# A change to a kernel

A Trainium2 kernel in raw Bass. Each change is traced through the code before it is run; then its result is given, and at the end why.

## The inputs

From the reference program:

~~~python
kernel_name = 'mk_xattn_ffn_d4_seqx_r8_e30cd0'
~~~

The reference program's inputs, by name, type and shape:

~~~text
x: float32 [4, 256, 128]
ctx_1024: float32 [4, 1601, 128]
mask_SxS2_fk1: float32 [256, 1601]
mask_1x1xSxS2_ik0: int32 [1, 1, 256, 1601]
L0_xattn_Wq: float32 [128, 128]
L0_xattn_bq: float32 [128]
L0_xattn_Wk: float32 [128, 128]
L0_xattn_bk: float32 [128]
L0_xattn_Wv: float32 [128, 128]
L0_xattn_bv: float32 [128]
L0_xattn_Wo: float32 [128, 128]
L0_xattn_bo: float32 [128]
L0_ffn_w_gate: float32 [512, 128]
L0_ffn_w_up: float32 [512, 128]
L0_ffn_w_down: float32 [128, 512]
L1_xattn_Wk: float32 [128, 128]
L1_xattn_Wv: float32 [128, 128]
L1_xattn_bv: float32 [128]
L1_xattn_Wq: float32 [128, 128]
L1_xattn_bq: float32 [128]
L1_xattn_Wo: float32 [128, 128]
L1_xattn_bo: float32 [128]
L1_ffn_ln1_w: float32 [128]
L1_ffn_ln1_b: float32 [128]
L1_ffn_w_qkv: float32 [128, 384]
L1_ffn_w_proj: float32 [128, 128]
L1_ffn_ln2_w: float32 [128]
L1_ffn_ln2_b: float32 [128]
L1_ffn_gate_w: float32 [128, 8]
L1_ffn_gate_b: float32 [8]
L1_ffn_w1: float32 [8, 128, 512]
L1_ffn_w2: float32 [8, 512, 128]
L2_xattn_w_q: float32 [128, 1024]
L2_xattn_w_k: float32 [128, 1024]
L2_xattn_w_v: float32 [128, 1024]
L2_xattn_w_o: float32 [1024, 128]
L2_ffn_clip_x: float32 [1]
L2_ffn_clip_down: float32 [1]
L2_ffn_w_gate: float32 [352, 128]
L2_ffn_w_up: float32 [352, 128]
L2_ffn_w_down: float32 [128, 352]
L3_xattn_Wq: float32 [128, 128]
L3_xattn_bq: float32 [128]
L3_xattn_Wk: float32 [128, 128]
L3_xattn_bk: float32 [128]
L3_xattn_Wv: float32 [128, 128]
L3_xattn_bv: float32 [128]
L3_xattn_Wo: float32 [128, 128]
L3_xattn_bo: float32 [128]
L3_ffn_U1: float32 [128, 32]
L3_ffn_V1: float32 [32, 512]
L3_ffn_b1: float32 [512]
L3_ffn_U2: float32 [512, 32]
L3_ffn_V2: float32 [32, 128]
L3_ffn_b2: float32 [128]
~~~

## The kernel

This version passes the check below. Parts that the changes do not touch are left out, as marked.

~~~python
from contextlib import ExitStack
import numpy as np
import concourse.bass as bass
from concourse import mybir
F32 = mybir.dt.float32
BF16 = mybir.dt.bfloat16
I32 = mybir.dt.int32
ALU = mybir.AluOpType
ACT = mybir.ActivationFunctionType
X = mybir.AxisListType.X
P = 128
D = 128
B, S, SC = 4, 256, 1601
TT = B * S // P
KT = (SC + P - 1) // P
SCP = KT * P
HEADS = 16
# ... lines 18 to 24 left out
EXPERTS, HID = 8, 512
# ... lines 26 to 29 left out
def pipelined(eng, total, unroll, lag, step, peel=1):
    for v in range(min(peel, total // unroll)):
        for k in range(unroll):
            step(v, k)
    if total > unroll * peel:
        with eng.Fori(peel, total // unroll) as v:
            for k in range(unroll):
                step(v, k)
    for i in range(total, total + lag):
        step(i // unroll, i % unroll)
class Link:
    def __init__(self, eng, sem, per_step=0):
        self.eng, self.sem, self.per_step = eng, sem, per_step
        self.base, self.n = 0, 0
    def at(self, t):
        self.base, self.n = t * self.per_step, 0
# ... lines 46 to 49 left out
class Core:
    def __init__(self, nc, ctx, inp):
        self.nc, self.ctx, self.inp = nc, ctx, inp
        self.sems = []
        self.x = self.sb(ctx, "x", [P, TT, D], F32)
        self.xn = self.sb(ctx, "xn", [P, TT, D], F32)
        self.xnT = self.sb(ctx, "xnT", [P, B * S], F32)
        self.ctxT = self.sb(ctx, "ctxT", [P, B, SCP], F32)
        self.ident = self.sb(ctx, "ident", [P, P], F32)
        self.identb = self.sb(ctx, "identb", [P, P], BF16)
        self.ones = self.sb(ctx, "ones", [P, P], F32)
        self.eps = self.sb(ctx, "eps", [P, 1], F32)
        self.bank = [ctx.enter_context(nc.psum_tensor(f"bank{i}", [P, 512], F32)) for i in range(4)]
        self.wide = [ctx.enter_context(nc.psum_tensor(f"wide{i}", [P, 1024], F32)) for i in range(2)]
        self.bank += [w[:, 512 * i:512 * (i + 1)] for w in self.wide for i in range(2)]
    def sb(self, ctx, name, shape, dt):
        return ctx.enter_context(self.nc.sbuf_tensor(name, shape, dt))
    def sem(self, name):
        self.sems.append(self.nc.alloc_semaphore(name=name))
        return self.sems[-1]
# ... lines 70 to 75 left out
    loaded, made = core.sem("start_loaded"), core.sem("start_made")
    with nc.Block() as block:
        @block.sync
        def _(sp):
            sp.dma_start(core.x[:, :, :], core.inp["x"].rearrange("(t p) d -> p t d", p=P)).then_inc(loaded, 16)
            sp.dma_start(core.ident[:, :], core.inp["ident"]).then_inc(loaded, 16)
            sp.wait_ge(loaded, 16 * 2)
        @block.vector
        def _(dve):
            dve.memset(core.ones[:, :], 1.0)
            dve.memset(core.eps[:, :], LN_EPS)
            dve.wait_ge(loaded, 16 * 2)
            dve.tensor_copy(core.identb[:, :], core.ident[:, :]).then_inc(made, 1)
            dve.wait_ge(made, 1)
def layernorm_stage(core, name, src, dst, dstT=None, affine=None, loads=(), ahead=()):
    nc = core.nc
    loaded, affine_in = core.sem(name + "_loaded"), core.sem(name + "_affine_in")
    chain, dev_ready, dev_done = core.sem(name + "_chain"), core.sem(name + "_var"), core.sem(name + "_std")
    normed, turned, copied = core.sem(name + "_normed"), core.sem(name + "_turned"), core.sem(name + "_copied")
# ... lines 95 to 101 left out
        block = ctx.enter_context(nc.Block())
        @block.sync
        def _(sp):
            n = 0
            if affine:
                for i in range(2):
                    sp.dma_start(wb[:, i, :], affine[i].partition_broadcast(P)).then_inc(affine_in, 16)
            for tile, dram in loads:
                sp.dma_start(tile, dram).then_inc(loaded, 16)
                n += 1
            for tile, dram, sem in ahead:
                sp.dma_start(tile, dram).then_inc(sem, 16)
            if n:
                sp.wait_ge(loaded, 16 * n)
        @block.scalar
        def _(act):
            act.wait_ge(dev_ready, 1)
            act.activation(std[:, :], var[:, :], ACT.Sqrt).then_inc(dev_done, 1)
            if dstT is not None:
                act.wait_ge(turned, 1)
                act.activation(dstT[:, 0:512], core.bank[0][:, :], ACT.Copy).then_inc(copied, 1)
        @block.tensor
        def _(pe):
            if dstT is not None:
                for t in range(TT):
                    pe.wait_ge(normed, t + 1)
                    ins = pe.transpose(core.bank[t // 4][:, (t % 4) * P:(t % 4 + 1) * P], dst[:, t, :], core.ident[:, :])
                    if t % 4 == 3:
                        ins.then_inc(turned, 1)
# ... lines 131 to 187 left out
        block = ctx.enter_context(nc.Block())
        kbank, vbank, qbank = core.bank[0:2], core.bank[2:4], core.bank[4:6]
        @block.sync
        def _(sp):
            if from_ctx:
                def load(v, k):
                    if isinstance(v, int) and 2 * v + k >= nb:
                        return
                    if not isinstance(v, int) or v > 0:
                        sp.wait_ge(v_ready, ng * (2 * v + k - 1))
                    sp.dma_start(ctxb[:, k, :], core.inp["ctxT"][:, 2 * v + k, :]).then_inc(ctx_in[k], 16)
                pipelined(sp, nb, 2, 0, load)
            for tile, dram in late_loads:
                sp.dma_start(tile, dram).then_inc(late, 16)
            if late_loads:
                sp.wait_ge(late, 16 * len(late_loads))
# ... lines 204 to 312 left out
def attention_stage(core, name, acc, wo, heads, dh, nk, load_operands, dmas, load_values, scores_rhs, lhs, vtile, mask):
    nc = core.nc
    units, kts = B * heads, (nk + P - 1) // P
    tiles = 2 * units
    UN = 8
    RING = UN // 2
    EXP, TURN, RECIP, PV, OUT, ACC = 1, 3, 3, 4, 5, 6
# ... lines 320 to 325 left out
    loaded = [core.sem(f"{name}_loaded{i}") for i in range(RING)]
# ... lines 327 to 330 left out
     acc_done, setup, passed) = (core.sem(f"{name}_{s}") for s in names)
    turned_out = [core.sem(f"{name}_turned_out{i}") for i in range(2)]
    s_bank, t_bank, u_bank, o_bank = core.bank[0:4], core.bank[4:6], core.bank[6], core.bank[7]
    with ExitStack() as ctx:
# ... lines 335 to 342 left out
        block = ctx.enter_context(nc.Block())
        def live(v, k, lag):
            return not isinstance(v, int) or 0 <= UN * v + k - lag < tiles
# ... lines 346 to 353 left out
        def _(sp):
            def step(v, k):
                u = RING * v + k
                if not isinstance(v, int) or v > 0:
                    sp.wait_ge(scores_ready, nch * (2 * u - 6))
                load_operands(sp, *place(u), k, loaded[k])
                if not isinstance(v, int) or v > 0:
                    sp.wait_ge(pv_done, 2 * u - 6)
                load_values(sp, *place(u), k, v_loaded[k])
            pipelined(sp, units, RING, 0, step)
        @block.tensor
        def _(pe):
            def score_chunk(v, k, c):
# ... lines 367 to 372 left out
                at, w = chunks[c]
                pe.matmul(s_bank[c][:, 0:w], lhs(k // 2, k % 2), scores_rhs(k // 2, b, at, w),
                          start=True, stop=True).then_inc(scores_ready, 1)
            def turn_group(v, k, g):
                t = UN * v + k - TURN
                kt, m = groups[g]
                bank, before = turns(v, k, g)
# ... lines 380 to 388 left out
            def value_group(v, k, g):
                t, c = UN * v + k - PV, (k - PV) // 2
                bank, before = turns(v, k - PV + TURN, g)
# ... lines 392 to 450 left out
        def _(dve):
# ... lines 452 to 455 left out
            def maxima(v, k, cs):
                t = UN * v + k
                for c in cs:
                    at, w = chunks[c]
# ... lines 460 to 493 left out
def bias_stage(core, name, acc, bv, wo_t, bo):
    nc = core.nc
    spread, mixed, added = core.sem(name + "_spread"), core.sem(name + "_mixed"), core.sem(name + "_added")
    with ExitStack() as ctx:
        bvb = core.sb(ctx, name + "_bvb", [P, P], F32)
        row = core.sb(ctx, name + "_row", [P, D], F32)
        block = ctx.enter_context(nc.Block())
        @block.tensor
        def _(pe):
            pe.wait_ge(spread, 1)
            pe.matmul(core.bank[0][:, 0:D], bvb[:, :], wo_t, start=True, stop=True).then_inc(mixed, 1)
        @block.vector
        def _(dve):
            dve.tensor_scalar(bvb[:, :], core.ones[:, :], bv, None, ALU.mult).then_inc(spread, 1)
            dve.wait_ge(mixed, 1)
            dve.tensor_tensor(row[:, :], core.bank[0][:, 0:D], bo, ALU.add).then_inc(added, 1)
            dve.wait_ge(added, 1)
            dve.tensor_tensor(acc[:, :, :], acc[:, :, :], row[:, :].unsqueeze(1).broadcast_to([P, TT, D]),
                              ALU.add).then_inc(added, 1)
            dve.wait_ge(added, 2)
def wide_project_stage(core, name, heads, dh, wq_blocks, wk_blocks, bq, scale, wv, qk_parts, v_rows):
# ... lines 515 to 522 left out
    w_in = [core.sem(f"{name}_w_in{i}") for i in range(2)]
# ... lines 524 to 526 left out
    with ExitStack() as ctx:
# ... lines 528 to 533 left out
        block = ctx.enter_context(nc.Block())
# ... lines 535 to 572 left out
        def _(pe):
# ... lines 574 to 592 left out
            def values(v, k):
# ... lines 594 to 596 left out
                for kt in range(KT):
                    for c, (at, w) in enumerate(halves):
# ... lines 599 to 601 left out
                        pe.matmul(vbank[(KT * nh * k + n) % 2][:, 0:w], ctxb[:, k, kt * P:(kt + 1) * P],
                                  wv[:, at:at + w], start=True, stop=True).then_inc(v_ready, 1)
            pipelined(pe, B, 2, 0, values)
        @block.scalar
        def _(act):
            def queries(v, k):
                m = 2 * v + k
                if not isinstance(v, int) or v > 0:
                    act.wait_ge(qk_stored[k], 16 * v)
                for j in range(per):
                    for c in range(2):
                        act.wait_ge(qk_ready, 2 * per * m + 2 * j + c + 1)
                        act.activation(qk[:, k, j, c * 512:(c + 1) * 512], qkbank[c][:, :], ACT.Copy).then_inc(qk_evac, 1)
            over_blocks(act, queries)
# ... lines 616 to 638 left out
def ffn0_stage(core, w):
# ... lines 640 to 644 left out
     added) = (core.sem("ffn0_" + s) for s in names)
    with ExitStack() as ctx:
# ... lines 647 to 664 left out
        block = ctx.enter_context(nc.Block())
        g_bank, u_bank, t_bank, d_bank = core.bank[0:2], core.bank[2:4], core.bank[4:6], core.bank[6:8]
        tb = [t_bank[i][:, :].bitcast(BF16) for i in range(2)]
        def live(v, k, lag):
            return not isinstance(v, int) or 0 <= 2 * v + k - lag < TT
        def early(v, k, lag, n):
            return isinstance(v, int) and 2 * v + k - lag < n
        @block.tensor
        def _(pe):
            pe.wait_ge(wc, 1)
            pe.matmul(g_bank[0][:, 0:3], core.ones[:, :], part[:, :], start=True, stop=True).then_inc(sums_ready, 1)
# ... lines 676 to 680 left out
            def step(v, k):
                t = 2 * v + k
                if live(v, k, 0):
# ... lines 684 to 686 left out
                    pe.matmul(u_bank[k][:, :], xqT[:, bass.ts(t, P)], wq[:, 1, :], start=True, stop=True).then_inc(gu_ready, 1)
                if live(v, k, 1):
# ... lines 689 to 701 left out
                    ins.then_inc(down_ready, 1)
            pipelined(pe, TT, 2, 1, step, peel=2)
        @block.scalar
        def _(act):
# ... lines 706 to 708 left out
            def step(v, k):
                t = 2 * v + k
                if live(v, k, 0):
# ... lines 712 to 714 left out
                    act.activation(gs[:, k, :], g_bank[k][:, :], ACT.Silu, scale=fgu[:, 0, bass.ts(t, 1)]).then_inc(silu_done, 1)
                if live(v, k, 1):
                    j = 1 - k
                    act.wait_ge(h_turned, t)
                    if not early(v, k, 1, 2):
                        act.wait_ge(down_ready, t - 2)
# ... lines 721 to 723 left out
        def _(dve):
# ... lines 725 to 750 left out
            def step(v, k):
                t = 2 * v + k
                if live(v, k, 0):
# ... lines 754 to 762 left out
                    dve.tensor_scalar(hf[:, k:k + 1], ham[:, k:k + 1], mean[:, 2:3], None, ALU.mult)
                    hl(dve.tensor_scalar(hsc[:, k:k + 1], hsc[:, k:k + 1], 127.0, None, ALU.mult))
                    hl(dve.tensor_scalar(hs[:, k, :], hs[:, k, :], hsc[:, k:k + 1], ROUND, ALU.mult, ALU.add))
                    if not early(v, k, 0, 2):
                        dve.wait_ge(h_turned, t - 1)
                    dve.tensor_scalar(hq[:, k, :], hs[:, k, :], ROUND, 127.0, ALU.subtract, ALU.min).then_inc(h_quantized, 1)
                if live(v, k, 1):
                    j = 1 - k
                    dve.wait_ge(down_ready, t)
# ... lines 772 to 848 stand in the diff
            link(dve.tensor_reduce(best[:, :], lg[:, :, :], X, ALU.max))
# ... lines 850 to 872 stand in the diff
             "exp_done", "gu_ready", "silu_done", "gu_read", "down_ready", "scaled", "out_turned", "w_copied", "xq_ready")
    (chain, w_quantized, w_turned, w_ready, col_ready, col_turned, top_ready, top_spread, exp_done, gu_ready,
     silu_done, gu_read, down_ready, scaled, out_turned, w_copied, xq_ready) = (core.sem("ffn2_" + s) for s in names)
    top_done = core.sem("ffn2_top_done")
    N = B * S
    NC = len(FF2_CHUNKS)
    with ExitStack() as ctx:
        sb = lambda n, shape, dt: core.sb(ctx, "ffn2_" + n, shape, dt)
# ... lines 881 to 900 left out
        block = ctx.enter_context(nc.Block())
        bank = core.bank
# ... lines 903 to 908 left out
        def _(pe):
# ... lines 910 to 915 left out
            for r in range(2):
                pe.wait_ge(col_ready, r + 1)
                pe.transpose(bank[7][0:1, 0:P], col[:, :], core.ident[:, :]).then_inc(col_turned, 1)
                pe.wait_ge(top_ready, r + 1)
                pe.matmul(bank[7][:, 128:129], core.ones[0:1, :], top[:, :], start=True, stop=True).then_inc(top_spread, 1)
# ... lines 921 to 932 left out
            for c in range(2):
# ... lines 934 to 936 left out
                ins.then_inc(down_ready, 1)
# ... lines 938 to 944 left out
        def _(act):
# ... lines 946 to 950 left out
            act.activation(gs[0:1, 0, 0:1], core.ones[0:1, 0:1], ACT.Silu).then_inc(w_ready, 1)
# ... lines 952 to 961 left out
        def _(dve):
            link = Link(dve, chain)
# ... lines 964 to 977 left out
            def scale_of(r, data):
# ... lines 979 to 981 left out
                dve.tensor_reduce(top[:, :], bank[7][0:1, 0:P], X, ALU.max).then_inc(top_ready, 1)
# ... lines 983 to 1002 left out
            for c in range(2):
                dve.wait_ge(down_ready, c + 1)
# ... lines 1005 to 1010 left out
def ffn3_stage(core, u1, v1, b1, u2, v2, b2):
    nc = core.nc
    names = ("p_ready", "p_out", "h_ready", "gelu_done", "q_ready", "q_out", "o_ready", "biased", "added", "stored")
    p_ready, p_out, h_ready, gelu_done, q_ready, q_out, o_ready, biased, added, stored = (core.sem("ffn3_" + s) for s in names)
    NC = FF3 // P
    with ExitStack() as ctx:
# ... lines 1017 to 1019 left out
        block = ctx.enter_context(nc.Block())
        bank = core.bank
        half = lambda c: slice(c * 512, (c + 1) * 512)
        @block.tensor
        def _(pe):
            for c in range(2):
                pe.matmul(bank[c][0:RANK, :], u1, core.xnT[:, half(c)], start=True, stop=True).then_inc(p_ready, 1)
            for c in range(2):
                pe.wait_ge(p_out, c + 1)
                for i in range(NC):
                    if c:
                        pe.wait_ge(gelu_done, i + 1)
                    pe.matmul(bank[2 + i][:, :], v1[:, i * P:(i + 1) * P], pT[:, half(c)],
                              start=True, stop=True).then_inc(h_ready, 1)
            for c in range(2):
                pe.wait_ge(gelu_done, NC * (c + 1))
# ... lines 1036 to 1045 left out
        def _(act):
            for c in range(2):
                for i in range(NC):
                    act.wait_ge(h_ready, NC * c + i + 1)
                    act.activation(hT[:, c, i, :], bank[2 + i][:, :], ACT.Gelu_apprx_tanh, bias=b1[:, i:i + 1]).then_inc(gelu_done, 1)
        @block.vector
        def _(dve):
            for c in range(2):
                dve.wait_ge(p_ready, c + 1)
                dve.tensor_copy(pT[:, half(c)], bank[c][0:RANK, :]).then_inc(p_out, 1)
            dve.tensor_tensor(core.x[:, :, :], core.x[:, :, :], b2.unsqueeze(1).broadcast_to([P, TT, D]), ALU.add).then_inc(biased, 1)
            for c in range(2):
                dve.wait_ge(q_ready, c + 1)
                dve.tensor_copy(qT[:, half(c)], bank[c][0:RANK, :]).then_inc(q_out, 1)
            dve.wait_ge(biased, 1)
            for c in range(2):
                dve.wait_ge(o_ready, c + 1)
                dve.tensor_tensor(core.x[:, 4 * c:4 * c + 4, :], core.x[:, 4 * c:4 * c + 4, :],
                                  bank[6 + c][:, :].rearrange("p (t d) -> p t d", d=D), ALU.add).then_inc(added, 1)
        @block.sync
        def _(sp):
            out = core.inp["out"].rearrange("(t p) d -> p t d", p=P)
            for c in range(2):
                sp.wait_ge(added, c + 1)
                sp.dma_start(out[:, 4 * c:4 * c + 4, :], core.x[:, 4 * c:4 * c + 4, :]).then_inc(stored, 16)
            sp.wait_ge(stored, 32)
def quad_attention_stage(core, name, acc, wot, load_operands, load_values, ks, qx, vs, mask, maskT):
    nc = core.nc
    UNITS, QUADS = B * HEADS, B * HEADS // 4
    RING, PRT, V_RING = 6, 6, 3
    TURN = 3
    half = (SC + 1) // 2
    PIECES = [(qt, at, min(half, SC - at)) for qt in range(2) for at in (0, half)]
    GROUPS = [(kt, min(2, KT - kt)) for kt in range(0, KT, 2)]
# ... lines 1080 to 1084 left out
     recip_done, normed, mixed, mixed_out, out_ready, added, setup) = (core.sem(f"{name}_{s}") for s in names)
    loaded = [core.sem(f"{name}_loaded{i}") for i in range(RING)]
# ... lines 1087 to 1089 left out
    with ExitStack() as ctx:
# ... lines 1091 to 1101 left out
        block = ctx.enter_context(nc.Block())
# ... lines 1103 to 1120 left out
        def _(sp):
            for u in range(UNITS):
                b, h = u // HEADS, u % HEADS
                if u >= RING:
                    sp.wait_ge(turned, NG * (u - RING + 1))
                load_operands(sp, b, h, u % RING, loaded[u % RING])
                if u % 4 == 0:
                    q = u // 4
                    if q >= V_RING:
                        sp.wait_ge(pv_done, q - V_RING + 1)
                    load_values(sp, b, h, q % V_RING, v_loaded[q % V_RING])
        @block.tensor
        def _(pe):
            def bank_free(s, item):
                if at_slot[s, item] < 3:
                    return
                t, before = slots[at_slot[s, item] - 3]
# ... lines 1138 to 1145 left out
            def score_piece(s, n):
# ... lines 1147 to 1152 left out
                qt, at, w = PIECES[n]
# ... lines 1154 to 1158 left out
            def turned_group(s, g):
# ... lines 1160 to 1167 left out
                for j in range(m):
                    at, keys = (kt + j) * P, min(P, SC - (kt + j) * P)
# ... lines 1170 to 1246 left out
        def _(act):
# ... lines 1248 to 1261 left out
            for s in range(LAST):
                for g in range(NG):
# ... lines 1264 to 1270 left out
                    if g == 3 and pair_rows(s) is not None:
                        p = pair_rows(s)
                        at = 2 * p % RING
# ... lines 1274 to 1345 left out
def row_quad_stage(core, name, acc, wot, load_operands, load_values, ks, qs, vs, mask):
    nc = core.nc
    UNITS, QUADS = B * HEADS, B * HEADS // 4
    RING, PRT, V_RING = 4, 6, 3
    half = (SC + 1) // 2
    PIECES = [(qt, at, min(half, SC - at)) for qt in range(2) for at in (0, half)]
    GROUPS = [[(qt, kt) for kt in range(g, g + 4)] for qt in range(2) for g in range(0, KT - 1, 4)] + [[(0, KT - 1), (1, KT - 1)]]
# ... lines 1353 to 1358 left out
     normed, mixed, mixed_out, out_ready, added, setup) = (core.sem(f"{name}_{s}") for s in names)
    loaded = [core.sem(f"{name}_loaded{i}") for i in range(RING)]
    v_loaded = [core.sem(f"{name}_v_loaded{i}") for i in range(V_RING)]
    S_WIDE, BANKS, U_BANK = core.wide, core.bank[0:3], core.bank[3]
    def live(s, lag):
        return 0 <= s - lag < UNITS
# ... lines 1365 to 1399 left out
        block = ctx.enter_context(nc.Block())
        @block.sync
        def _(sp):
            for u in range(UNITS):
                b, h = u // HEADS, u % HEADS
                if u >= RING:
                    sp.wait_ge(scored, 4 * (u - RING) + 4)
                load_operands(sp, b, h, u % RING, loaded[u % RING])
                if u % 4 == 0:
                    q = u // 4
                    if q >= V_RING:
                        sp.wait_ge(pv_done, q - V_RING + 1)
                    load_values(sp, b, h, q % V_RING, v_loaded[q % V_RING])
# ... lines 1413 to 1606 left out
def project_stage(core, name, w, bias, scale, src, src_in, ck, k_rows, q_rows, v_rows, row=None, mask_work=()):
# ... lines 1608 to 1629 left out
        block = ctx.enter_context(nc.Block())
# ... lines 1631 to 1704 left out
        def _(pool):
            for c in range(2):
                pool.wait_ge(qpart2, c + 1)
                pool.tensor_tensor(half(qp[:, 2, :], c), half(qf, c), half(qp[:, 1, :], c), ALU.subtract).then_inc(qpart3, 1)
            for n in range(total):
                pool.wait_ge(part2, n + 1)
                pool.tensor_tensor(part(n, 2), left(n), part(n, 1), ALU.subtract).then_inc(part3, 1)
# ... lines 1712 to 1755 left out
def masked_head_layer(core, name, ln, acc, replaced):
    nc, inp = core.nc, core.inp
# ... lines 1758 to 1760 left out
    STACK, RING, V_RING, LAST_ROW = 72, 6 if replaced else 4, 3, MAX_ROW + 6
    half = (SC + 1) // 2
    with ExitStack() as ctx:
        sb = lambda n, shape, dt=F32: core.sb(ctx, f"{name}_{n}", shape, dt)
# ... lines 1765 to 1797 left out
                def step(dve):
                    if first:
                        dve.wait_ge(mask_in, 16 * sum(sem is mask_in for _, _, sem in ahead))
                    return change(dve, out[:, at:at + size], given[:, at:at + size])
# ... lines 1802 to 1825 left out
def self_attention_layer(core, name, acc, qkv_w, zeros, wot):
    nc = core.nc
    UNITS, PAIRS, QUADS = B * HEADS, B * HEADS // 2, B * HEADS // 4
    PER_BATCH, KTS = HEADS // 2, S // P
    STACK, ROWS_AT, TURN, PV, OUT = 72, 2, 3, 6, 7
# ... lines 1831 to 1836 left out
    with ExitStack() as ctx:
# ... lines 1838 to 1850 left out
        loaded = [core.sem(f"{name}_loaded{i}") for i in range(PER_BATCH)]
# ... lines 1852 to 1862 left out
        block = ctx.enter_context(nc.Block())
# ... lines 1864 to 1872 left out
        def _(sp):
            for i in range(PER_BATCH):
                for h in (2 * i, 2 * i + 1):
                    keys = k_parts[0, h, :, :, :].rearrange("i d c -> (i d) c").unsqueeze(0).broadcast_to([3, 24, B * S])
                    sp.dma_start(ks[0:STACK, h, :], keys).then_inc(loaded[i], 16)
                    sp.dma_start(qx[0:STACK, h, :], q_stack[h, :, :, :, :].rearrange("j i d c -> (j i d) c")).then_inc(loaded[i], 16)
                if i == 0:
                    sp.dma_start(vs[:, :, :], v_rows[0, :, :, :]).then_inc(v_loaded, 16)
            sp.wait_ge(v_loaded, 16)
# ... lines 1882 to 2012 left out
        def _(dve):
            dve.memset(U_BANK[:, 0:S], 0.0).then_inc(setup, 1)
            for t in range(LAST):
# ... lines 2016 to 2022 left out
                if batch_at(t, 9) is not None:
                    b = batch_at(t, 9)
                    tiles = acc[:, 2 * b:2 * b + 2, :]
# ... lines 2026 to 2058 left out
def pair_layer(core, name, acc, wq, wk, wv, wo):
    nc = core.nc
    DH, GROUPS = 64, B * HEADS // 2
    STEPS, SPARE = 2 * GROUPS, KT * P - SC
    RING = core.bank[0:3]
    U_BANK, S_WIDE = core.bank[3], core.wide
    SLOTS = ("T0", "T1", "X0", "T2", "T3", "X1", "O", "T4", "T5", "X2", "T6", "X3")
# ... lines 2066 to 2070 left out
    def has(s, k):
        kind = SLOTS[k][0]
# ... lines 2073 to 2084 left out
    PIECES = [(0, 1024), (1024, SC - 1024)]
    def score_count(s, p, h):
        return 4 * s + 2 * p + h + 1
    with ExitStack() as ctx:
# ... lines 2089 to 2094 left out
        zeros = core.sb(ctx, name + "_zeros", [P, 1024], F32)
# ... lines 2096 to 2099 left out
        block = ctx.enter_context(nc.Block())
# ... lines 2101 to 2103 left out
        def flat(g):
            return sc[:, g % 2, :, :].rearrange("p h c -> p (h c)")
        @block.tensor
        def _(pe):
            def bank_free(s, k):
                before, j = s, k
                while True:
                    before, j = (before, j - 3) if j >= 3 else (before - 1, j + len(SLOTS) - 3)
# ... lines 2112 to 2121 left out
            def scores(s, p):
# ... lines 2123 to 2126 left out
                at, width = PIECES[p]
# ... lines 2128 to 2137 left out
            def turn(s, k, i):
                t = s - 1
                bank_free(s, k)
                if i == 0:
                    pe.wait_ge(cleared, 1)
                    pe.wait_ge(exp_done, 2 * t + 1)
                if i == 3:
                    pe.wait_ge(exp_done, 2 * t + 2)
                for j in range(4 * i, min(4 * i + 4, 2 * KT)):
                    ins = pe.transpose(RING[k % 3][:, (j % 4) * P:(j % 4 + 1) * P], flat(t)[:, j * P:(j + 1) * P],
                                       core.ident[:, :])
                ins.then_inc(item_ready, 1)
# ... lines 2150 to 2165 left out
            def emit(s, k):
                if not has(s, k):
                    return
                kind, i = SLOTS[k][0], int(SLOTS[k][1:] or 0)
# ... lines 2170 to 2209 left out
        def take(eng, copy, scaled, s, k, freed):
            if not has(s, k):
                return
            kind, i = SLOTS[k][0], int(SLOTS[k][1:] or 0)
# ... lines 2214 to 2229 left out
        def _(act):
            copy = lambda out, src: act.activation(out, src, ACT.Copy)
            for s in range(-2, STEPS + 2):
                for k in (0, 1, 2, 3, 4, 7, 8, 10):
                    take(act, copy, None, s, k, freed_by_act)
                if 0 <= s < STEPS:
                    act.wait_ge(max_ready, s + 1)
                    for h in range(2):
                        if h == 0 and s >= 4:
                            act.wait_ge(recip_done, s - 3)
                        act.activation(sc[:, s % 2, h, 0:SC], sc[:, s % 2, h, 0:SC], ACT.Exp, bias=nmx[:, s % 2, h:h + 1],
                                       scale=1.0, accum_out=tot[:, s % 4, h:h + 1]).then_inc(exp_done, 1)
        @block.vector
        def _(dve):
# ... lines 2244 to 2247 left out
            def drain(s, p):
                at, w = PIECES[p]
                for h in range(2):
# ... lines 2251 to 2253 left out
                    dve.tensor_tensor_reduce(sc[:, s % 2, h, at:at + w], S_WIDE[h][:, 0:w], zeros[:, 0:w], 1.0, LOWEST,
                                             ALU.add, ALU.max, mx[:, s % 2, h, p:p + 1]).then_inc(drained, 1)
            for s in range(-2, STEPS + 2):
# ... lines 2257 to 2276 left out
                if 0 <= s < STEPS:
                    drain(s, 1)
                    dve.wait_ge(drained, score_count(s, 1, 1))
                    dve.tensor_reduce(nmx[:, s % 2, :], mx[:, s % 2, :, :], X, ALU.max, negate=True).then_inc(max_ready, 1)
# ... lines 2281 to 2287 left out
        def _(dve):
            dve.memset(tile, 0.0).then_inc(done, 1)
            dve.wait_ge(done, 1)
def build(nc, inp):
    with ExitStack() as top:
        core = Core(nc, top, inp)
# ... lines 2294 to 2301 left out
        with ExitStack() as ctx:
            sb = lambda n, shape, dt=F32: core.sb(ctx, n, shape, dt)
            wv, wot, cols, bo = sb("a1_wv", [P, D]), sb("a1_wot", [P, 1, D]), sb("a1_cols", [P, 2]), sb("a1_bo", [P, D])
            zeros = sb("a1_zeros", [P, 512])
# ... lines 2306 to 2313 left out
        with ExitStack() as ctx:
            sb = lambda n, shape, dt=F32: core.sb(ctx, n, shape, dt)
            y = sb("f1_y", [P, TT, D])
            layernorm_stage(core, "ln1f", core.x, y)
            with ExitStack() as inner:
                sbi = lambda n, shape, dt=F32: core.sb(inner, n, shape, dt)
                w, wot, zeros = sbi("m1_w", [P, 3, D]), sbi("m1_wot", [P, D]), sbi("m1_zeros", [P, 512])
                layernorm_stage(core, "ln1s", y, core.xn, core.xnT, affine=(inp["ln1_w"], inp["ln1_b"]), loads=[
                    (w[:, :, :], inp["m1_w"]), (wot[:, :], inp["m1_wot"])])
# ... lines 2323 to 2332 stand in the diff
            wq, wk, wv = (sb("a2_" + n, [P, HEADS * 64]) for n in ("wq", "wk", "wv"))
            wo = sb("a2_wo", [P, HEADS // 2, D])
            layernorm_stage(core, "ln2a", core.x, core.xn, core.xnT, loads=[
                (wq[:, :], inp["a2_wq"]), (wk[:, :], inp["a2_wk"]), (wv[:, :], inp["a2_wv"]), (wo[:, :, :], inp["a2_wo"])])
            pair_layer(core, "a2", core.x, wq, wk, wv, wo)
        core.end_layer()
        with ExitStack() as ctx:
            sb = lambda n, shape, dt=F32: core.sb(ctx, n, shape, dt)
# ... lines 2341 to 2356 left out
            ffn3_stage(core, u1[:, :], v1[:, :], b1, u2, v2[:, :], b2[:, :])
def lay_out(inputs):
    g = {k: np.asarray(v) for k, v in inputs.items()}
    a = {"x": g["x"].reshape(B * S, D), "ident": np.eye(P, dtype=np.float32)}
    ctxT = np.zeros((P, B, SCP), np.float32)
    ctxT[:, :, :SC] = g["ctx_1024"].transpose(2, 0, 1)
    a["ctxT"] = ctxT
    a["mask0"] = g["mask_SxS2_fk1"]
    a["mask3"] = g["mask_1x1xSxS2_ik0"].reshape(S, SC)
# ... lines 2366 to 2371 stand in the diff
        a[n + "_cols"] = np.stack([g[pre + k] for k in ("bq", "bk", "bv")], 1)
        a[n + "_bo"] = g[pre + "bo"]
    a["f0_w"] = np.stack([g["L0_ffn_w_gate"].T, g["L0_ffn_w_up"].T,
                          g["L0_ffn_w_down"].T.reshape(4, P, D).transpose(1, 0, 2).reshape(P, FF0)], 1)
    a["a1_wq"], a["a1_wk"], a["a1_wv"] = g["L1_xattn_Wq"].T, g["L1_xattn_Wk"], g["L1_xattn_Wv"].T
    a["a1_wot"], a["a1_bo"] = g["L1_xattn_Wo"].T, g["L1_xattn_bo"]
    a["a1_cols"] = np.stack([g["L1_xattn_bq"], g["L1_xattn_bv"]], 1)
    a["m1_w"] = g["L1_ffn_w_qkv"].reshape(D, 3, D)
    a["m1_wot"] = g["L1_ffn_w_proj"]
# ... lines 2381 to 2402 left out
def kernel(**inputs):
# ... lines 2404 to 2407 left out
    inp = {n: nc.dram_tensor("in_" + n, a.shape, mybir.dt.from_np(a.dtype), kind="ExternalInput").ap()
           for n, a in arrays.items()}
    inp["out"] = nc.dram_tensor("out_x", (B * S, D), F32, kind="ExternalOutput").ap()
# ... lines 2411 to 2413 left out
~~~

## The check

Each version is built for the chip and then run in the instruction-level simulator with its race detector on. The run must end, and the outputs must be finite and agree with the reference within bounds. A version can fail by a data race, a semaphore race, a deadlock, NaN or inf, wrong values, a read of memory that it has not written, or a refusal by the build. The simulator fills memory that was never written with NaN and refuses most reads of bytes that still belong to an earlier tile. The race detector takes semaphore waits and drains, with what follows from them, as order. Queue order serves between TensorE's matmuls and transposes, except in the row-tile case below; on another engine it does not order a compute instruction's write after an earlier compute instruction's read, whatever the distance. It also counts as data races, when nothing orders them, two engines on one PSUM bank and 32-partition quadrant, reads included; two matmuls from different row tiles of one tiling mode into one bank and quadrant; and two Pool instructions in which different Q7 cores both read or both write the same 16 partitions, the cores being counted from each operand's start partition. A wait on an engine's compute instruction covers its earlier compute instructions. Most reads of SBUF or PSUM bytes last written under another tensor's name are refused, padding included.

## Change 1, to the kernel above

~~~diff
--- before.py
+++ after.py
@@ -772,77 +772,125 @@
                     tile = core.x[:, t - 1, :]
                     dve.scalar_tensor_tensor(tile, d_bank[j][:, 0:D], hf[:, j:j + 1], tile, ALU.mult, ALU.add).then_inc(added, 1)
             pipelined(dve, TT, 2, 1, step, peel=2)
-def moe_stage(core, y, zT, w1, w2, gw, gb, rank):
+def routed_moe_stage(core, y, z, w1, w2s, w_in, gw, gb, rank, upper, steps):
     nc = core.nc
+    SLOTS, RING = TT + EXPERTS - 1, 4
+    GROUPS = [(0, 1), (1, 3), (3, 7), (7, SLOTS)]
+    sorted_in = nc.dram_tensor("moe_sorted_in", (SLOTS * P, D), F32, kind="Internal").ap()
+    sorted_out = nc.dram_tensor("moe_sorted_out", (SLOTS * P, D), F32, kind="Internal").ap()
     gc = core.sem("moe_chain")
-    names = ("logits_ready", "up_ready", "gelu_done", "down_ready", "added")
-    logits_ready, up_ready, gelu_done, down_ready, added = (core.sem("moe_" + s) for s in names)
-    w_in = [core.sem(f"moe_w_in{i}") for i in range(2)]
-    steps = 2 * EXPERTS
+    names = ("logits_ready", "picked", "counted", "ranks_ready", "count_ready", "placed", "slots_ready", "scattered",
+             "turned", "turned_in", "up_ready", "gelu_done", "down_ready", "drained", "stored", "summed")
+    (logits_ready, picked, counted, ranks_ready, count_ready, placed, slots_ready, scattered, turned, turned_in, up_ready,
+     gelu_done, down_ready, drained, stored, summed) = (core.sem("moe_" + s) for s in names)
+    loaded = [core.sem(f"moe_loaded{i}") for i in range(len(GROUPS))]
+    up_in = [core.sem(f"moe_up_in{i}") for i in range(RING)]
+    gathered = [core.sem(f"moe_gathered{i}") for i in range(2)]
+    group_of = [i for i, (a, b) in enumerate(GROUPS) for _ in range(a, b)]
     with ExitStack() as ctx:
-        w1b = core.sb(ctx, "moe_w1b", [P, 2, HID], F32)
-        w2b = core.sb(ctx, "moe_w2b", [P, 2, 4, D], F32)
-        hid = core.sb(ctx, "moe_hid", [P, 2, 4, 512], F32)
-        lg = core.sb(ctx, "moe_lg", [P, TT, EXPERTS], F32)
-        best = core.sb(ctx, "moe_best", [P, TT], F32)
-        pick = core.sb(ctx, "moe_pick", [P, TT, EXPERTS], F32)
+        sb = lambda n, shape, dt=F32: core.sb(ctx, "moe_" + n, shape, dt)
+        lg, pick, best = sb("lg", [P, TT, EXPERTS]), sb("pick", [P, TT, EXPERTS]), sb("best", [P, TT])
+        local = sb("local", [P, EXPERTS])
+        over, tiles = sb("over", [P, EXPERTS, EXPERTS]), sb("tiles", [P, EXPERTS])
+        before, base, after = sb("before", [P, EXPERTS, EXPERTS]), sb("base", [P, EXPERTS]), sb("after", [P, EXPERTS])
+        at, row, row_i = sb("at", [P, TT, EXPERTS]), sb("row", [P, TT]), sb("row_i", [P, TT], mybir.dt.uint32)
+        passed, which = sb("passed", [P, SLOTS, EXPERTS]), sb("which", [P, SLOTS])
+        which_i = sb("which_i", [P, SLOTS], I32)
+        slots_in, xT = sb("slots_in", [P, SLOTS, D]), sb("xT", [P, 2, P])
+        hid, out = sb("hid", [P, 2, 4, P]), sb("out", [P, SLOTS, D])
+        got, w1b = sb("got", [P, TT, D]), sb("w1b", [P, RING, HID])
         block = ctx.enter_context(nc.Block())
-        up_bank, down_bank, g_bank = core.bank[0:4], core.bank[4:6], core.bank[6]
-        def live(v, k, lag):
-            return not isinstance(v, int) or 0 <= 4 * v + k - lag < steps
-        def early(v, k, lag, n):
-            return isinstance(v, int) and 4 * v + k - lag < n
+        g_bank, up_bank, t_bank, d_bank = core.bank[0], core.bank[1:3], core.bank[3:5], core.bank[5:7]
+        n_bank = core.bank[7]
         @block.sync
         def _(sp):
-            def step(v, k):
-                e = 2 * v + k
-                if not isinstance(v, int) or v > 0:
-                    sp.wait_ge(down_ready, 2 * (e - 1))
-                sp.dma_start(w1b[:, k, :], w1[e]).then_inc(w_in[k], 16)
-                sp.dma_start(w2b[:, k, :, :], w2[e]).then_inc(w_in[k], 16)
-            pipelined(sp, EXPERTS, 2, 0, step)
+            def load_up(s):
+                e = sp.value_load(which_i[0:1, s:s + 1], min_val=0, max_val=EXPERTS - 1)
+                sp.dma_start(w1b[:, s % RING, :], w1[bass.ds(e, 1), :, :].rearrange("o p h -> (o p) h")).then_inc(up_in[s % RING], 16)
+            sp.wait_ge(slots_ready, 1)
+            for s in range(RING):
+                load_up(s)
+            sp.wait_ge(scattered, 16 * TT)
+            for i, (a, b) in enumerate(GROUPS):
+                sp.dma_start(slots_in[:, a:b, :], sorted_in[a * P:b * P, :].rearrange("(s p) d -> p s d", p=P)).then_inc(loaded[i], 16)
+            for s in range(SLOTS):
+                if s + RING < SLOTS:
+                    sp.wait_ge(up_ready, s + 1)
+                    load_up(s + RING)
+                sp.wait_ge(drained, s + 1)
+                sp.dma_start(sorted_out[s * P:(s + 1) * P, :], out[:, s, :]).then_inc(stored, 16)
+        @block.gpsimd
+        def _(pool):
+            pool.wait_ge(placed, 1)
+            for t in range(TT):
+                pool.indirect_dma_start(sorted_in[:, :], bass.IndirectOffsetOnAxis(ap=row_i[:, t:t + 1], axis=0), z[:, t, :],
+                                        None).then_inc(scattered, 16)
+            pool.wait_ge(stored, 16 * SLOTS)
+            for t in range(TT):
+                pool.indirect_dma_start(got[:, t, :], None, sorted_out[:, :],
+                                        bass.IndirectOffsetOnAxis(ap=row_i[:, t:t + 1], axis=0)).then_inc(gathered[t // 4], 16)
         @block.tensor
         def _(pe):
             for t in range(TT):
-                ins = pe.matmul(g_bank[:, t * EXPERTS:(t + 1) * EXPERTS], zT[:, t * P:(t + 1) * P], gw,
-                                start=True, stop=True)
+                ins = pe.matmul(g_bank[:, t * EXPERTS:(t + 1) * EXPERTS], core.xnT[:, t * P:(t + 1) * P], gw, start=True, stop=True)
             ins.then_inc(logits_ready, 1)
-            def step(v, k):
-                i = 4 * v + k
-                if live(v, k, 0):
-                    if k % 2 == 0:
-                        pe.wait_ge(w_in[k // 2], 32 * (v + 1))
-                    for c in range(4):
-                        if not early(v, k, 0, 1):
-                            pe.wait_ge(gelu_done, 4 * (i - 1) + c + 1)
-                        pe.matmul(up_bank[c][:, :], w1b[:, k // 2, c * P:(c + 1) * P],
-                                  zT[:, (k % 2) * 512:(k % 2 + 1) * 512], start=True, stop=True).then_inc(up_ready, 1)
-                if live(v, k, 1):
-                    j = (k - 1) % 4
-                    pe.wait_ge(gelu_done, 4 * i)
-                    if not early(v, k, 1, 2):
-                        pe.wait_ge(added, 4 * (i - 2))
-                    for q in range(4):
-                        for c in range(4):
-                            ins = pe.matmul(down_bank[j % 2][:, q * D:(q + 1) * D], hid[:, j % 2, c, q * P:(q + 1) * P],
-                                            w2b[:, j // 2, c, :], start=(c == 0), stop=(c == 3))
-                    ins.then_inc(down_ready, 1)
-            pipelined(pe, steps, 4, 1, step)
+            flat = lg[:, :, :].rearrange("p t e -> p (t e)")
+            pe.wait_ge(picked, 1)
+            pe.matmul(g_bank[:, 0:TT * EXPERTS], upper, flat, start=True, stop=False)
+            for t in range(TT - 1):
+                m = TT - 1 - t
+                ins = pe.matmul(g_bank[:, (t + 1) * EXPERTS:TT * EXPERTS].rearrange("p (t e) -> p t e", e=EXPERTS), core.ones[:, :],
+                                lg[:, t, :].unsqueeze(1).broadcast_to([P, m, EXPERTS]), start=False, stop=t == TT - 2)
+            ins.then_inc(ranks_ready, 1)
+            pe.wait_ge(counted, 1)
+            pe.matmul(n_bank[:, 0:EXPERTS], core.ones[:, :], local[:, :], start=True, stop=True).then_inc(count_ready, 1)
+            pe.wait_ge(slots_ready, 1)
+            pe.wait_ge(w_in, 16)
+            def turn(s):
+                pe.wait_ge(loaded[group_of[s]], 16)
+                if s >= 2:
+                    pe.wait_ge(turned_in, s - 1)
+                pe.transpose(t_bank[s % 2][:, 0:P], slots_in[:, s, :], core.ident[:, :]).then_inc(turned, 1)
+            def up(s):
+                pe.wait_ge(turned_in, s + 1)
+                pe.wait_ge(up_in[s % RING], 16 * (s // RING + 1))
+                if s >= 2:
+                    pe.wait_ge(gelu_done, s - 1)
+                for c in range(4):
+                    ins = pe.matmul(up_bank[s % 2][:, c * P:(c + 1) * P], w1b[:, s % RING, c * P:(c + 1) * P], xT[:, s % 2, :],
+                                    start=True, stop=True)
+                ins.then_inc(up_ready, 1)
+            def down(s, e):
+                pe.wait_ge(gelu_done, s + 1)
+                if s >= 2:
+                    pe.wait_ge(drained, s - 1)
+                for c in range(4):
+                    ins = pe.matmul(d_bank[s % 2][:, 0:D], hid[:, s % 2, c, :], w2s[:, bass.ds(e * HID + c * D, D)],
+                                    start=(c == 0), stop=(c == 3))
+                ins.then_inc(down_ready, 1)
+            expert = {}
+            for s in range(SLOTS + 2):
+                if s < SLOTS:
+                    expert[s] = pe.value_load(which_i[0:1, s:s + 1], min_val=0, max_val=EXPERTS - 1)
+                    turn(s)
+                if 1 <= s <= SLOTS:
+                    up(s - 1)
+                if s >= 2:
+                    down(s - 2, expert[s - 2])
         @block.scalar
         def _(act):
-            def step(v, k):
-                i = 4 * v + k
-                for c in range(4):
-                    act.wait_ge(up_ready, 4 * i + c + 1)
-                    if c == 0 and not early(v, k, 0, 2):
-                        act.wait_ge(down_ready, i - 1)
-                    act.activation(hid[:, k % 2, c, :], up_bank[c][:, :], ACT.Gelu_apprx_tanh).then_inc(gelu_done, 1)
-            pipelined(act, steps, 4, 0, step)
+            for s in range(SLOTS):
+                act.wait_ge(up_ready, s + 1)
+                if s >= 2:
+                    act.wait_ge(down_ready, s - 1)
+                act.activation(hid[:, s % 2, :, :], up_bank[s % 2][:, :].rearrange("p (c t) -> p c t", c=4),
+                               ACT.Gelu_apprx_tanh).then_inc(gelu_done, 1)
         @block.vector
         def _(dve):
             link = Link(dve, gc)
             wide = lambda a: a.unsqueeze(1).broadcast_to([P, TT, EXPERTS])
             each = lambda a: a.unsqueeze(2).broadcast_to([P, TT, EXPERTS])
+            square = [P, EXPERTS, EXPERTS]
             dve.wait_ge(logits_ready, 1)
             link(dve.tensor_tensor(lg[:, :, :], g_bank[:, 0:TT * EXPERTS].rearrange("p (t e) -> p t e", e=EXPERTS),
                                    wide(gb), ALU.add))
@@ -850,23 +898,47 @@
             link(dve.tensor_tensor(pick[:, :, :], lg[:, :, :], each(best[:, :]), ALU.is_equal))
             link(dve.tensor_tensor(pick[:, :, :], pick[:, :, :], wide(rank), ALU.mult))
             link(dve.tensor_reduce(best[:, :], pick[:, :, :], X, ALU.max))
-            link(dve.tensor_tensor(lg[:, :, :], pick[:, :, :], each(best[:, :]), ALU.is_equal))
-            def step(v, k):
-                if live(v, k, 1):
-                    i = 4 * v + k
-                    j = (k - 1) % 4
-                    e = 2 * v + (k - 1) // 2
-                    dve.wait_ge(down_ready, i)
-                    for q in range(4):
-                        t = 4 * (j % 2) + q
-                        tile = y[:, t, :]
-                        if not early(v, k, 1, 2):
-                            dve.wait_ge(added, 4 * (i - 3) + q + 1)
-                        dve.scalar_tensor_tensor(tile, down_bank[j % 2][:, q * D:(q + 1) * D], lg[:, t, bass.ts(e, 1)],
-                                                 tile, ALU.mult, ALU.add).then_inc(added, 1)
-            pipelined(dve, steps, 4, 1, step)
-            dve.wait_ge(added, 4 * steps)
-            link(dve.tensor_tensor(core.x[:, :, :], core.x[:, :, :], y[:, :, :], ALU.add))
+            dve.tensor_tensor(lg[:, :, :], pick[:, :, :], each(best[:, :]), ALU.is_equal).then_inc(picked, 1)
+            dve.wait_ge(picked, 1)
+            dve.tensor_reduce(local[:, :], lg[:, :, :].rearrange("p t e -> p e t"), X, ALU.add).then_inc(counted, 1)
+            dve.wait_ge(count_ready, 1)
+            link(dve.tensor_tensor(over[:, :, :], n_bank[:, 0:EXPERTS].unsqueeze(2).broadcast_to(square),
+                                   steps[:, 0:EXPERTS].unsqueeze(1).broadcast_to(square), ALU.is_gt))
+            link(dve.tensor_reduce(tiles[:, :], over[:, :, :], X, ALU.add))
+            link(dve.tensor_tensor(before[:, :, :], tiles[:, :].unsqueeze(1).broadcast_to(square),
+                                   steps[:, 16 + SLOTS:16 + SLOTS + EXPERTS * EXPERTS].rearrange("p (a b) -> p a b", b=EXPERTS),
+                                   ALU.mult))
+            link(dve.tensor_reduce(base[:, :], before[:, :, :], X, ALU.add))
+            dve.wait_ge(ranks_ready, 1)
+            link(dve.scalar_tensor_tensor(at[:, :, :], wide(base[:, :]), float(P),
+                                          g_bank[:, 0:TT * EXPERTS].rearrange("p (t e) -> p t e", e=EXPERTS), ALU.mult, ALU.add))
+            link(dve.tensor_tensor(at[:, :, :], at[:, :, :], lg[:, :, :], ALU.mult))
+            link(dve.tensor_reduce(row[:, :], at[:, :, :], X, ALU.add))
+            dve.tensor_copy(row_i[:, :], row[:, :]).then_inc(placed, 1)
+            link(dve.tensor_tensor(after[:, :], base[:, :], tiles[:, :], ALU.add))
+            link(dve.tensor_tensor(passed[:, :, :], after[:, :].unsqueeze(1).broadcast_to([P, SLOTS, EXPERTS]),
+                                   steps[:, 16:16 + SLOTS].unsqueeze(2).broadcast_to([P, SLOTS, EXPERTS]), ALU.is_le))
+            link(dve.tensor_reduce(which[:, :], passed[:, :, :], X, ALU.add))
+            link(dve.tensor_scalar(which[:, :], which[:, :], float(EXPERTS - 1), None, ALU.min))
+            dve.tensor_copy(which_i[:, :], which[:, :]).then_inc(slots_ready, 1)
+            dve.tensor_tensor(core.x[:, :, :], core.x[:, :, :], y[:, :, :], ALU.add).then_inc(summed, 1)
+            def take_turned(s):
+                dve.wait_ge(turned, s + 1)
+                if s >= 2:
+                    dve.wait_ge(up_ready, s - 1)
+                dve.tensor_copy(xT[:, s % 2, :], t_bank[s % 2][:, 0:P]).then_inc(turned_in, 1)
+            for s in range(SLOTS + 2):
+                if s < SLOTS:
+                    take_turned(s)
+                if s >= 2:
+                    dve.wait_ge(down_ready, s - 1)
+                    dve.tensor_copy(out[:, s - 2, :], d_bank[s % 2][:, 0:D]).then_inc(drained, 1)
+            dve.wait_ge(summed, 1)
+            for i in range(2):
+                tiles_i = core.x[:, 4 * i:4 * i + 4, :]
+                dve.wait_ge(gathered[i], 16 * 4)
+                dve.tensor_tensor(tiles_i, tiles_i, got[:, 4 * i:4 * i + 4, :], ALU.add).then_inc(summed, 1)
+            dve.wait_ge(summed, 3)
 def ffn2_stage(core, w_gu, w_down, clips):
     nc = core.nc
     names = ("chain", "w_quantized", "w_turned", "w_ready", "col_ready", "col_turned", "top_ready", "top_spread",
@@ -2323,10 +2395,15 @@
                 zero_mask_stage(core, "m1_zeroed", zeros[:, :])
                 self_attention_layer(core, "m1", y, w, zeros, wot[:, :])
             gw, gb, rank = sb("e1_gw", [P, EXPERTS]), sb("e1_gb", [P, EXPERTS]), sb("e1_rank", [P, EXPERTS])
+            upper, steps = sb("e1_upper", [P, P]), sb("e1_steps", [P, 16 + TT + EXPERTS - 1 + EXPERTS * EXPERTS])
+            w2s, w_in = sb("e1_w2", [P, EXPERTS * HID]), core.sem("e1_w_in")
             layernorm_stage(core, "ln1e", y, core.xn, core.xnT, affine=(inp["ln2_w"], inp["ln2_b"]), loads=[
                 (gw[:, :], inp["e1_gw"]), (gb[:, :], inp["e1_gb"].partition_broadcast(P)),
-                (rank[:, :], inp["rank"].partition_broadcast(P))])
-            moe_stage(core, y, core.xnT, inp["e1_w1"], inp["e1_w2"], gw[:, :], gb[:, :], rank[:, :])
+                (rank[:, :], inp["rank"].partition_broadcast(P)), (upper[:, :], inp["upper"]),
+                (steps[:, :], inp["steps"].partition_broadcast(P))], ahead=[
+                (w2s[:, :].rearrange("p (e h) -> p e h", e=EXPERTS), inp["e1_w2"].rearrange("e p c d -> p e (c d)"), w_in)])
+            routed_moe_stage(core, y, core.xn, inp["e1_w1"], w2s[:, :], w_in, gw[:, :], gb[:, :], rank[:, :], upper[:, :],
+                             steps[:, :])
         core.end_layer()
         with ExitStack() as ctx:
             sb = lambda n, shape, dt=F32: core.sb(ctx, n, shape, dt)
@@ -2366,6 +2443,9 @@
     a["mask3T"] = np.ones((SCP, S), g["mask_1x1xSxS2_ik0"].dtype)
     a["mask3T"][:SC] = a["mask3"].T
     a["rank"] = np.arange(EXPERTS, 0, -1).astype(np.float32)
+    a["upper"] = np.triu(np.ones((P, P), np.float32), 1)
+    a["steps"] = np.concatenate([np.arange(16) * P, np.arange(TT + EXPERTS - 1),
+                                 np.tril(np.ones((EXPERTS, EXPERTS)), -1).reshape(-1)]).astype(np.float32)
     for n, pre in (("a0", "L0_xattn_"), ("a3", "L3_xattn_")):
         a[n + "_w"] = np.stack([g[pre + k].T for k in ("Wq", "Wk", "Wv")], 1)
         a[n + "_wot"] = g[pre + "Wo"].T
~~~

### Trace

1. Hunks in order.
 - `moe_stage` becomes `routed_moe_stage`. It adds DRAM `sorted_in`/`sorted_out` (15·128 = 1920 rows), new semaphores, new SBUF tiles, and banks 0 (gates), 1–2 (up), 3–4 (turn), 5–6 (down), 7 (counts).
 - Sync: register-indexed `w1` loads, group loads from `sorted_in`, stores to `sorted_out`.
 - Pool: 8 scatters of `z` and 8 gathers into `got`.
 - PE: rank and count matmuls, then turn/up/down over 15 slots. ACT: Gelu per slot.
 - DVE: slot arithmetic, PSUM copies, final adds.
 - Build: `upper`, `steps`, `w2s`, and `w_in` through `ahead`. `lay_out`: the constants `upper` and `steps`.

2. Gate arithmetic. `upper` is strictly upper triangular, so out[m] sums k < m, the rank inside a tile. The ones matmuls add tile t's counts to columns 8(t+1)..64, for t = 0..6. The first has start=True over columns 0..64 and the rest have start=False, so written bits are set and they accumulate, in PE order. DVE's logits read precedes `picked`, which PE waits for before rewriting bank 0. Is anything still reading bank 0? DVE's next read waits on `ranks_ready`. Closed.

3. Constants. `steps` has 16 + 15 + 64 = 95 columns, and the tile has 16 + 8 + 8 − 1 + 64 = 95. `over` compares a count with 0,128..896, giving ceil(count/128), up to 8. `before` takes tiles[b] for b < a, so `base` is an exclusive prefix. The sum of ceilings is at most 8 + 7 = 15. `which` counts experts whose end is at or below s and is clamped to 7. Row is base·128 + rank, unique per token, below 1920. Routing is right.

4. `w2s` layout. The DMA writes p, e, (c d), hence column e·512 + c·128, matching `bass.ds(e * HID + c * D, D)`. One DMA reaches `w_in` = 16 and PE waits 16. Bytes and name agree.

5. Up weights ring. Loads 0..3 follow `slots_ready`. Load 4 waits `up_ready` 1, which follows PE's `up_in[0]` wait of 16, so the next 16 cannot blend with the first; slot 4 waits 32. Load 14 waits `up_ready` 11, for slot 10, with the same ring index 2. No mixed increments here.

6. Slot pipeline buffers.
 - t_bank: turn(2) waits `turned_in` 1; turn(14) waits 13, slot 12 copied.
 - xT: take_turned(2) waits `up_ready` 1.
 - up_bank: up(2) waits `gelu_done` 1. hid: ACT slot 2 waits `down_ready` 1.
 - d_bank: down(2) waits `drained` 1; DVE trip s waits `down_ready` s−1, the completion of slot s−2.

 Every reuse has its wait, and PE writes and DVE/ACT reads of one bank never coincide.

7. Does the loop lock? PE trip 0 turns slot 0. Trip 1 turns 1, then up(0) wants `turned_in` 1, given by DVE trip 0. Trip 2 turns 2 after `turned_in` 1, runs up(1) after `turned_in` 2, and down(0) after `gelu_done` 1. DVE trip 2 takes slot 2 needing `up_ready` 1, then `down_ready` 1. At trip 14, up(13) needs load 13, issued by Sync at s = 9 after `drained` 9, all earlier. The last trip, 16, does down(14) after `drained` 13. Sync's waits trail PE by four slots. No cycle.

8. DRAM ordering. `scattered` is waited at 128, its total over 8 DMAs. Each `loaded[i]` has one DMA. `stored` totals 240 and Pool waits 240. `gathered[i]` has four DMAs, waited at 64. The Trainium skill warns that a shared DMA semaphore is unsafe at intermediate values; only totals are used. The 8 scatters write `sorted_in` without order between them, but the row indices are distinct. Whether the detector resolves indirect rows is not shown; by actual address nothing overlaps.

9. Who writes `sorted_in` before its first read? The tensor is `kind="Internal"`, 1920 rows. The only writer is
 `pool.indirect_dma_start(sorted_in[:, :], ...row_i[:, t:t + 1]...), z[:, t, :]`
 eight times 128 rows, which is 1024 distinct rows. The readers,
 `slots_in[:, a:b, :], sorted_in[a * P:b * P, :]` for (0,1), (1,3), (3,7), (7,15),
 cover all 1920 rows. So 896 rows are read on every input though nothing wrote them: the tails of partial tiles and the slots after the last expert. No memset of `slots_in` and no zero store to `sorted_in` stands in the diff.

10. Could those rows be harmless? By value, perhaps: a padding token stays its own column of `xT`, its own column of `hid`, its own row of `out`, and the gathers name only the rows in `row_i`. That holds if the transpose passes values through; the Trainium skill describes a PE transpose as a MATMUL with identity in transpose mode and does not say how a NaN travels. A product with identity zeros would spread a NaN across the slot. Independently of that, the check names a read of unwritten memory as a failure and fills such memory with NaN, so the Sync load of group 0 or 1, the transpose, or the Gelu meets it.

11. Remaining places. core.x adds: x + y raises `summed` to 1, DVE waits for it, then adds `got` halves after `gathered`, ending at 3. `core.xn` as `z` is the tensor the layernorm transposes into xnT. PSUM operands: one per DVE instruction. `row_i` and `which_i` are not rewritten after `placed` and `slots_ready`. Register capacity for the fifteen `value_load` calls per engine is not shown.

12. Weighing. Synchronisation and arithmetic hold in the printed lines. The unwritten padding of `sorted_in` is certain on every schedule, 896 rows whatever the routing. It should first surface as a read of never-written memory at the group loads or their consumers, with NaN on the way the nearest alternative label. A pass would need unwritten DRAM to be tolerated and the transpose to keep NaN columns apart.

Verdict before the run: it reads memory that it has not written, or goes out of bounds (chance of passing: 17 in 100).

### Result

The version produced NaN or inf.

~~~text
NonfiniteError: moe_sorted_in has 16256 nan elements, 99.21875%
~~~

## Trying a fix

Step 9 found it. `moe_sorted_in` is refused at the group 0 load: slot 0 holds 128 · 128 = 16384 elements, and 16256 = 127 · 128 of them (99.21875%) are NaN, so one row was scattered. Padding needs finite bytes in DRAM, ordered before the scatters.

~~~diff
--- before.py
+++ after.py
@@ -780,4 +780,5 @@
     sorted_out = nc.dram_tensor("moe_sorted_out", (SLOTS * P, D), F32, kind="Internal").ap()
     gc = core.sem("moe_chain")
+    cleared, filled = core.sem("moe_cleared"), core.sem("moe_filled")
     names = ("logits_ready", "picked", "counted", "ranks_ready", "count_ready", "placed", "slots_ready", "scattered",
              "turned", "turned_in", "up_ready", "gelu_done", "down_ready", "drained", "stored", "summed")
@@ -805,4 +806,6 @@
         @block.sync
         def _(sp):
+            sp.wait_ge(cleared, 1)
+            sp.dma_start(sorted_in[:, :].rearrange("(s p) d -> p s d", p=P), slots_in[:, :, :]).then_inc(filled, 16)
             def load_up(s):
                 e = sp.value_load(which_i[0:1, s:s + 1], min_val=0, max_val=EXPERTS - 1)
@@ -822,4 +825,5 @@
         @block.gpsimd
         def _(pool):
+            pool.wait_ge(filled, 16)
             pool.wait_ge(placed, 1)
             for t in range(TT):
@@ -888,4 +892,5 @@
         @block.vector
         def _(dve):
+            dve.memset(slots_in[:, :, :], 0.0).then_inc(cleared, 1)
             link = Link(dve, gc)
             wide = lambda a: a.unsqueeze(1).broadcast_to([P, TT, EXPERTS])
~~~

All 1920 rows become zero before any scatter, and every padding row then stays zero through transpose, Gelu and down product. `slots_in` is reloaded only after `scattered` reaches 128, which follows `filled`, so its reuse is ordered. No SBUF is added. Two more semaphores could pass the limit. Other risks that the first fault may have hidden are the handling of the indirect rows by the race detector, and the later slot pipeline and gathers. Chance of passing: 82 in 100.

The patched version passed the check.

The pass confirms that defined padding in `sorted_in` removes the NaN, and that the two semaphores and the reuse of `slots_in` are accepted in the simulator; the patched version was not run on a chip. The patch cures the fault. Its added order, clear, fill, then scatter, is needed, and no part of the change is lost. That the group 0 load was refused is an inference from its size, as the message names no instruction. `sorted_out` needs no fill, since all fifteen slots are stored.

## Why change 1 failed

The rule is the check's own: memory never written is filled with NaN, and values must be finite. Before the change, `moe_stage` had no such buffer: it read its tokens from `zT` and its weights from inputs, with no padded DRAM copy in between.

On a chip the leftovers may be finite, and padding rows are never gathered. Whether a leftover NaN would spread through the transpose to real tokens in its slot is not run, so harm is unclear.

The trace in hindsight. The forecast before the first run was right on the cause, and step 9 decided it. Step 12 is false in form: it said the fault "should first surface as a read of never-written memory", while the result was NaN or inf, the label that step ranked second. Step 10 named the load of group 0 among the candidates, and the size in the message fits that group alone among the loads. The result does not settle how NaN travels through the transpose (step 10). The pass of the patched version shows that indirect-row tracking (step 8) and register capacity (step 11) raised no objection. No second fault showed.

To carry over. When a change scatters rows into a padded DRAM buffer and then loads it densely, count the rows written against the rows loaded, and look for a fill of the rest that is ordered before the load, and before the scatter too where the fill also covers the scattered rows.
